# A change to a kernel

A Trainium2 kernel in raw Bass. Each change is traced through the code before it is run; then its result is given, and at the end why.

## The inputs

The reference program's inputs, by name, type and shape:

~~~text
L0_attn_x: float32 [4, 512, 256]
L0_attn_Wx: float32 [512, 256]
L0_attn_Wz: float32 [512, 256]
L0_attn_WB: float32 [8192, 256]
L0_attn_WC: float32 [8192, 256]
L0_attn_Wdt: float32 [64, 256]
L0_attn_Wlam: float32 [64, 256]
L0_attn_Wth: float32 [4096, 256]
L0_attn_A_log: float32 [64]
L0_attn_Bn_w: float32 [128]
L0_attn_Cn_w: float32 [128]
L0_attn_B_bias: float32 [64, 128]
L0_attn_C_bias: float32 [64, 128]
L0_attn_Wout: float32 [256, 512]
L0_ffn_Wr: float32 [64, 256]
L0_ffn_Wg: float32 [64, 256, 96]
L0_ffn_Wu: float32 [64, 256, 96]
L0_ffn_Wd: float32 [64, 96, 256]
~~~

## The kernel

This version passes the check below. Parts that the changes do not touch are left out, as marked.

~~~python
from contextlib import ExitStack, nullcontext
import numpy as np
import concourse.bass as bass
from concourse import mybir
F32 = mybir.dt.float32
F32R = mybir.dt.float32r
I32, U32 = mybir.dt.int32, mybir.dt.uint32
ALU = mybir.AluOpType
ACT = mybir.ActivationFunctionType
AX_X = mybir.AxisListType.X
P = 128
BATCH, SEQ, D = 4, 512, 256
SG = 2
KD = D // P
NE, NI, TOPK = 64, 96, 8
# ... lines 16 to 25 stand in the diff
NC = SEQ // CL
DIN = NH * HP
KI = DIN // P
UN = 4
# ... lines 30 to 36 left out
class Signal:
    def __init__(self, every, ctx, nc, name, ahead=0, unit=1):
        self.sem, self.first, self.unit = ctx.enter_context(nc.semaphore(name)), 1 + ahead, unit
        every.append(self)
    def at(self, n):
        return n * self.unit + self.first
def split_matmul(e, dst, pairs, start, stop):
    n, c, ins = len(pairs) * 3, 0, None
    for (ah, al), (mh, ml) in pairs:
        for a, m in ((ah, mh), (al, mh), (ah, ml)):
            ins = e.matmul(dst, a, m, start=start and c == 0, stop=stop and c == n - 1,
# ... lines 48 to 50 left out
def build(nc, x_in, w_gu, w_down, w_router, w_att, w_x, w_z, w_dtl, w_dth, a_log, w_out, bias_in, norm_w_in,
          rank_in, ident_in, cst_in, out):
    with ExitStack() as ctx:
        signals = []
        def ev(name, ahead=0):
            return Signal(signals, ctx, nc, name, ahead)
# ... lines 57 to 62 left out
        bank = [ctx.enter_context(nc.psum_tensor(f"bank{i}", [P, SEQ], F32)) for i in range(8)]
        sb = sb_in(ctx)
# ... lines 65 to 72 left out
        wr_sb = sb("wr_sb", [P, KD, NE])
# ... lines 74 to 79 left out
        cst = sb("cst", [P, at_col])
        constant = lambda n: cst[:, CST[n][0]:CST[n][0] + CST[n][1]]
        one_hot = constant("one_hot")
        before, every = sb("before", [P, P], F32R), sb("every", [P, P], F32R)
# ... lines 84 to 90 stand in the diff
            sb = sb_in(ffn_ctx)
            wgu = sb("wgu", [P, NE, KD, NI2])
# ... lines 93 to 99 stand in the diff
            rank_raw = xt[1][:, :, :].rearrange("p t d -> p (t d)")[:, 0:2 * P + 2]
            xg = [xh[:, :, :].bitcast(F32).rearrange("p k (b d) -> p (k b) d", d=D), xl[:, :, :].bitcast(F32).rearrange("p k (b d) -> p (k b) d", d=D),
                  sb("xg2", [P, 4, D])]
            slot, nth, fourth = (sb(n, [P, RT * TOPK]) for n in ("slot", "nth", "fourth"))
            wd = [sb(f"wd{i}", [NI, D]) for i in range(NWD)]
# ... lines 105 to 107 left out
            ys = [sb(f"ys{i}", [P, 4, D]) for i in range(NYS)]
            acc = [sb(f"acc{i}", [P, D]) for i in range(2)]
            with ExitStack() as route_ctx:
                sb = sb_in(route_ctx)
                xn1, xc1, sq1 = (sb(n, [P, KD, SEQ]) for n in ("xn1", "xc1", "sq1"))
# ... lines 113 to 119 stand in the diff
        xbc = [sb(f"xbc{i}", [P, 4, SEQ]) for i in range(4)]
        rot = [sb(f"rot{i}", [P, 4, SEQ]) for i in range(2)]
        tmp = sb("tmp", [P, 4, SEQ])
        cs_sn = [sb(f"cs_sn{i}", [P, 2, SEQ]) for i in range(2)]
# ... lines 124 to 139 left out
        wb_raw, th_raw = keep[:, 0:4, :].rearrange("p t d -> p (t d)"), sb("th_raw", [P, D])
        acc4, ykq = keep[:, 4:8, :], sb("ykq", [P, D])
        stage = [ykq, th_raw]
# ... lines 143 to 155 left out
        one, cum = sb("one", [P, 1]), sb("cum", [P, SEQ])
        ones = one[:, :].to_broadcast([P, SEQ])
# ... lines 158 to 172 left out
        row_dram = nc.dram_tensor("row_dram", [NP, 2, ROWW], F32, kind="Internal").ap()
        rr_dram = [nc.dram_tensor(f"rr_dram{i}", [8, SEQ], F32, kind="Internal").ap() for i in range(2)]
        a_const, a_x = arr("a_const"), arr("a_x")
        a_wgu, a_out = arr("a_wgu"), arr("a_out")
        a_zf, a_sc = [arr(f"a_zf{i}") for i in range(NH2)], soft("a_sc")
        a_sp = [soft(f"a_sp{i}") for i in range(2)]
        a_xg, a_wd, a_ys = ([arr(f"{n}{i}") for i in range(c)] for n, c in (("a_xg", NXG), ("a_wd", NWD), ("a_ys", NYS)))
        a_yk = [soft(f"a_yk{i}") for i in range(TOPK)]
# ... lines 181 to 183 left out
        e_lg, e_sub, e_ex, e_chain, e_mask, e_rank, e_tc, e_row = (
            ev(n) for n in "e_lg e_sub e_ex e_chain e_mask e_rank e_tc e_row".split())
        e_idx, e_owner, e_w8, e_xtT, e_xt = (ev(n) for n in "e_idx e_owner e_w8 e_xtT e_xt".split())
        e_xgT, e_xe, e_gu, e_sl, e_hh, e_hTm, e_hT, e_dn, e_ys = (
# ... lines 188 to 194 left out
        def stream(s):
            if isinstance(s, int):
                return lambda k: xs[:, s, k, :]
            return lambda k: xs[:, bass.ds(s, 1), k, :].rearrange("p a t -> p (a t)")
        e_rb = ev("e_rb")
        LN_TILES = [(xc, sq, xn, xh, xl, std, rstd, bank[2], bank[3]),
                    (xc1, sq1, xn1, None, None, std1, rstd1, bank[4], bank[5])]
        def layernorm_pe(e, r, streams):
# ... lines 203 to 213 left out
            for r, x, xc, sq, xn, h, l, std, rstd, mb, vb in runs:
                e.wait_ge(e_rstd.sem, e_rstd.at(r + 1))
                for t in range(TT):
                    ins = e.matmul(mb[:, t * P:(t + 1) * P], rstd[:, t:t + 1].to_broadcast([P, P]), ident[:, :], start=True, stop=True)
                ins.then_inc(e_rb.sem, 1)
        def layernorm_dve(e, r, streams, b=None):
            runs = [(r + i, x) + LN_TILES[i] for i, x in enumerate(streams)]
            for r, x, xc, sq, xn, h, l, std, rstd, mb, vb in runs:
                e.wait_ge(e_mean.sem, e_mean.at(r + 1))
                for k in range(KD):
                    ins = e.tensor_tensor(xc[:, k, :], x(k), mb[:, :], ALU.subtract)
# ... lines 225 to 228 left out
            for r, x, xc, sq, xn, h, l, std, rstd, mb, vb in runs:
                e.wait_ge(e_rb.sem, e_rb.at(r + 1))
                for k in range(KD):
                    e.tensor_tensor(xn[:, k, 0:SEQ], xc[:, k, :], mb[:, :], ALU.mult).then_inc(e_xn.sem, 1)
            for r, x, xc, sq, xn, h, l, std, rstd, mb, vb in runs if b is not None else ():
                for k in range(KD):
                    e.wait_ge(e_xh.sem, e_xh.at(KD * b + k + 1))
                    e.tensor_tensor(l[:, k, :], xn[:, k, 0:SEQ], h[:, k, :].bitcast(F32), ALU.subtract).then_inc(e_xl.sem, 1)
        def layernorm_act(e, r, streams, b=None):
# ... lines 238 to 242 left out
                e.wait_ge(e_var.sem, e_var.at(r + 1))
                e.activation(std[:, :], vb[:, 0:TT], ACT.Sqrt, bias=eps_ln[:, 0:1]).then_inc(e_std.sem, 1)
            for r, x, xc, sq, xn, h, l, std, rstd, mb, vb in runs if b is not None else ():
# ... lines 246 to 252 stand in the diff
        xTb, gub, hTb, dnb, aTb = bank[0:2], bank[2:4], bank[4], bank[5:7], bank[7]
        half_streams = lambda h: [stream(h * SG + s) for s in range(SG)]
        per_half = lambda a, h, n: a[:, h * n:h * n + n] if isinstance(h, int) else a[:, bass.ds(h * n, n)]
        def route_pe(e, g, h, r):
            e.wait_ge(e_xt.sem, e_xt.at(4 * g))
            e.wait_ge(e_owner.sem, e_owner.at(g))
            layernorm_pe(e, r, half_streams(h))
            for s in range(SG):
                x = (xn, xn1)[s]
                e.wait_ge(e_xn.sem, e_xn.at(KD * (r + s + 1)))
                for t in range(TT):
                    for k in range(KD):
                        ins = e.matmul(lgb[:, (s * TT + t) * NE:(s * TT + t + 1) * NE], x[:, k, t * P:(t + 1) * P], wr_sb[:, k, :],
# ... lines 266 to 276 left out
            for t in range(RT - 1):
                n = RT - 1 - t
                e.matmul(rkb[:, (t + 1) * NE:].rearrange("p (t n) -> p t n", n=NE), every[:, :],
                         chosen[:, t, :].unsqueeze(1).to_broadcast([P, n, NE]), start=False, stop=t == RT - 2, skip_group_check=True)
            for t in range(RT):
                ins = e.matmul(cntb, every[:, :], chosen[:, t, :], start=t == 0, stop=t == RT - 1)
            ins.then_inc(e_rank.sem, 1)
            e.wait_ge(e_tc.sem, e_tc.at(g + 1))
            e.transpose(rowb, ecol[:, 0:1], ident[:, :]).then_inc(e_row.sem, 1)
        def route_act(e, g, h, r):
            layernorm_act(e, r, half_streams(h))
            e.wait_ge(e_sub.sem, e_sub.at(g + 1))
            e.activation(ex[:, :, :], lg[:, :, :], ACT.Exp).then_inc(e_ex.sem, 1)
# ... lines 290 to 299 stand in the diff
                slots = slot8[:, :, k:k + 1].to_broadcast([P, RT, NE])
                ins = e.tensor_tensor(ex[:, :, :], lg[:, :, :], slots, ALU.is_equal)
            elif i % 3 == 1:
                ins = e.scalar_tensor_tensor(ex[:, :, :], ex[:, :, :], 0.5, comb[:, :, :], ALU.mult, ALU.mult)
            else:
                ins = e.tensor_reduce(per_half(w8, h, RT)[:, :, k], ex[:, :, :], AX_X, ALU.add)
            ins.then_inc(e_mt.sem, 1)
            e.wait_ge(e_mt.sem, e_mt.at(g * 3 * TOPK + i + 1))
        def route_dve(e, g, h, r):
            n = [0]
            def step(ins, alone=False):
                ins.then_inc(e_chain.sem, 1)
                n[0] += 1
                e.wait_ge(e_chain.sem, e_chain.at(g * CHAIN + n[0]))
                if alone:
                    e.nop(nofuse=True)
            layernorm_dve(e, r, half_streams(h))
            logits = lgb[:, 0:RT * NE].rearrange("p (t n) -> p t n", t=RT)
            wide = lambda a: a[:, :].unsqueeze(2).to_broadcast([P, RT, NE])
            per_expert = lambda a: a[:, :].unsqueeze(1).to_broadcast([P, RT, NE])
            e.wait_ge(e_lg.sem, e_lg.at(SG * (g + 1)))
            step(e.tensor_reduce(lmax[:, :], logits, AX_X, ALU.max))
            e.tensor_tensor(lg[:, :, :], logits, wide(lmax), ALU.subtract).then_inc(e_sub.sem, 1)
            e.wait_ge(e_ex.sem, e_ex.at(g + 1))
            e.nop(nofuse=True)
            for t in range(RT):
                ins = e.max(top[:, t, :], ex[:, t, :])
            step(ins, True)
            for t in range(RT):
                ins = e.match_replace(rest[:, t, :], top[:, t, :], ex[:, t, :], -1.0)
            step(ins)
            e.tensor_scalar(chosen[:, :, :], rest[:, :, :], 0.0, None, ALU.is_lt).then_inc(e_mask.sem, 1)
            step(e.scalar_tensor_tensor(comb[:, :, :], rest[:, :, :], 0.0, ex[:, :, :], ALU.is_lt, ALU.mult))
            step(e.tensor_reduce(wsum[:, :], comb[:, :, :], AX_X, ALU.add))
            step(e.reciprocal(wrec[:, :], wsum[:, :]))
# ... lines 335 to 348 stand in the diff
            step(ins)
            step(e.tensor_scalar(slot[:, :], slot8[:, :, :].rearrange("p t k -> p (t k)"), -1.0, None, ALU.add))
            for part, rows in ((nth, P), (fourth, 4 * P)):
                step(e.tensor_scalar(part[:, :], slot[:, :], 1.0 / rows, -0.5 + 0.5 / rows, ALU.mult, ALU.add))
                step(e.tensor_scalar(part[:, :], part[:, :], MAGIC, None, ALU.add))
                step(e.tensor_scalar(part[:, :], part[:, :], -MAGIC, None, ALU.add))
            step(e.tensor_scalar(fourth[:, :], fourth[:, :], 4.0 * P - 4.0, None, ALU.mult))
# ... lines 356 to 362 stand in the diff
                    owner_dve(e, g, h)
            if h == 1:
                owner_dve(e, g, h)
            e.nop(nofuse=True).then_inc(e_w8.sem, 1)
            assert n[0] <= CHAIN
            for _ in range(CHAIN - n[0]):
                e.sem_inc(e_chain.sem, 1)
        GI = {0: 0, 2: 1, 3: 2}
        def scattered(e, h, c):
            if h == 1:
                e.wait_ge(a_sc.sem, a_sc.at(RT * TOPK * (c + 1)))
            for i in range(2 if h == 0 else 0):
                e.wait_ge(a_sp[i].sem, a_sp[i].at(RT * TOPK // 2 * (c + 1)))
        def scatter_pool(e, g, t):
            h = g % NH2
# ... lines 378 to 399 stand in the diff
            e.wait_ge(a_yk[k].sem, a_yk[k].at(u + 1))
            if k == 0:
                if u >= 2:
                    e.wait_ge(e_aT.sem, e_aT.at(u - 1))
                e.tensor_scalar(acc[u % 2][:, :], yk[:, k, :], w, None, ALU.mult).then_inc(e_cm.sem, 1)
            else:
                e.wait_ge(e_cm.sem, e_cm.at(u * TOPK + k))
                e.scalar_tensor_tensor(acc[u % 2][:, :], yk[:, k, :], w, acc[u % 2][:, :], ALU.mult, ALU.add).then_inc(e_cm.sem, 1)
        def token_pe(e, g, t):
            u = GI[g] * RT + t
            e.wait_ge(e_cm.sem, e_cm.at((u + 1) * TOPK))
            e.wait_ge(e_xo.sem, e_xo.at(u))
            for m in range(KD):
                ins = e.transpose(aTb[:, m * P:(m + 1) * P], acc[u % 2][:, m * P:(m + 1) * P], ident[:, :])
            ins.then_inc(e_aT.sem, 1)
        def token_dve(e, g, t):
# ... lines 416 to 426 stand in the diff
                if n % 4 == 0:
                    e.wait_ge(a_xg[f % NXG].sem, a_xg[f % NXG].at(f // NXG + 1))
                if B + n >= 2:
                    e.wait_ge(e_xe.sem, e_xe.at(B + n - 1))
                for k in range(KD):
                    ins = e.transpose(xTb[n % 2][:, k * P:(k + 1) * P], xg[f % NXG][:, n % 4, k * P:(k + 1) * P], ident[:, :])
                ins.then_inc(e_xgT.sem, 1)
            def gate_up(n, v):
                e.wait_ge(e_xe.sem, e_xe.at(B + n + 1))
# ... lines 436 to 442 stand in the diff
                e.wait_ge(e_hh.sem, e_hh.at(B + n + 1))
                e.wait_ge(e_hT.sem, e_hT.at(B + n))
                e.transpose(hTb[0:NI, 0:P], hh[n % 2][:, :], ident[:, :]).then_inc(e_hTm.sem, 1)
            def down(n):
                e.wait_ge(e_hT.sem, e_hT.at(B + n + 1))
                e.wait_ge(a_wd[n % NWD].sem, a_wd[n % NWD].at((B + n) // NWD + 1))
# ... lines 449 to 454 stand in the diff
            v = owners(0)
            x_in_feature_rows(0)
            for n in range(LB + 2):
                if n + 1 < LB:
                    x_in_feature_rows(n + 1)
                if n < LB:
                    gate_up(n, v[n % 4])
                if 0 <= n - 1 < LB:
                    h_in_rows(n - 1)
                if n >= 2:
# ... lines 465 to 473 stand in the diff
                e.wait_ge(e_xgT.sem, e_xgT.at(B + n + 1))
# ... lines 475 to 488 stand in the diff
                e.wait_ge(e_sl.sem, e_sl.at(B + n + 1))
                if B + n >= 2:
                    e.wait_ge(e_hTm.sem, e_hTm.at(B + n - 1))
                e.tensor_tensor(hh[n % 2][:, :], sg[n % 2][:, :], gub[n % 2][:, NI:NI2], ALU.mult).then_inc(e_hh.sem, 1)
            def hidden_rows(n):
                e.wait_ge(e_hTm.sem, e_hTm.at(B + n + 1))
# ... lines 495 to 546 stand in the diff
            load_down(1, v[1])
            if c == 0:
                e.wait_ge(e_w8.sem, e_w8.at(NH2))
            load_x(0)
            load_x(1)
            for n in range(LB + 4):
                if n + 2 < LB:
# ... lines 554 to 558 left out
                if n % 4 == 0 and n + 8 < LB:
                    load_x(n // 4 + 2)
        def ffn_pe(e, c, r):
# ... lines 562 to 564 left out
            for t in range(RT if c else 0):
                token_pe(e, NH2 * c + 1, t)
# ... lines 567 to 570 left out
        def ffn_dve(e, c, r):
# ... lines 572 to 574 left out
            for t in range(RT if c else 0):
                for k in range(TOPK):
                    combine_dve(e, NH2 * c + 1, t, k)
                token_dve(e, NH2 * c + 1, t)
# ... lines 579 to 593 stand in the diff
                e.dma_start(wgu[:, n], w_gu[:, n]).then_inc(a_wgu.sem, 16)
            if c == 0:
                zero_fill_sp(e, 1, 1)
            blocks_sp(e, c)
        e_gc, e_ic, e_az, e_tk, e_xst = (ev(n) for n in "e_gc e_ic e_az e_tk e_xst".split())
        a_gk = soft("a_gk")
        gathers = lambda b: isinstance(b, int)
        def index_pool(e, n, q, j, first):
            c = bass.ds(first + q, 1) if not isinstance(first + q, int) else slice(first + q, first + q + 1)
            e.tensor_copy(ic[j % 2][:, :], idx[:, c]).then_inc(e_ic.sem, 1)
            e.wait_ge(e_ic.sem, e_ic.at(n + 1))
            e.nop(nofuse=True)
        def gather_turn_pool(e, b, n, q, j):
# ... lines 607 to 613 stand in the diff
            c = RT * TOPK + b * NP + q
            w = w[:, c:c + 1] if isinstance(c, int) else w[:, bass.ds(c, 1)]
            acc = acc4[:, tile, :].rearrange("p a d -> p (a d)")
            e.wait_ge(e_az.sem, e_az.at(b + 1))
            e.wait_ge(a_gk.sem, a_gk.at(n + 1))
            e.nop(nofuse=True)
            e.scalar_tensor_tensor(acc, ykq[:, :], w, acc, ALU.mult, ALU.add).then_inc(e_gc.sem, 1)
# ... lines 621 to 627 left out
        def tokens_dve(e, b):
            e.wait_ge(e_tk.sem, e_tk.at(b + 1))
            for i in range(2):
                x = xs[:, SG + b, :, i * 2 * P:(i + 1) * 2 * P].rearrange("p m (t c) -> p m t c", t=2)
                e.tensor_tensor(x, x, bank[6 + i][:, :].rearrange("p (t m c) -> p m t c", t=2, m=KD), ALU.add)
        def stage_act(e, b, n, q, it, j):
            tile = (b - SG) * TT + (it >> 1)
            e.wait_ge(a_sp[j % 2].sem, a_sp[j % 2].at(RT * TOPK // 2 + (b - SG) * (NP // 2) + it * 2 + j // 2))
            e.nop(nofuse=True)
            e.activation(stage[j % 2][:, :], keep[:, bass.ds(tile, 1), :].rearrange("p a d -> p (a d)"), ACT.Copy).then_inc(e_xst.sem, 1)
        def scatter_turn_pool(e, b, n, q, it, j):
            e.wait_ge(a_sp[j % 2].sem, a_sp[j % 2].at(RT * TOPK // 2 + (b - SG) * (NP // 2) + it * 2 + j // 2))
            e.nop(nofuse=True)
# ... lines 641 to 653 stand in the diff
        a_wb, a_th = [arr(f"a_wb{i}") for i in range(2)], [arr(f"a_th{i}") for i in range(2)]
        a_aw, a_tw = arr("a_aw"), arr("a_tw")
        a_wbr, a_thr = arr("a_wbr"), arr("a_thr")
        a_wst, a_tst = [arr(f"a_wst{i}") for i in range(2)], [arr(f"a_tst{i}") for i in range(2)]
        e_wbh, e_wbs, e_thh, e_ths = (ev(n) for n in "e_wbh e_wbs e_thh e_ths".split())
        is_first = lambda b: isinstance(b, int) and b == 0
        pair_of = lambda a, q: a[q] if isinstance(q, int) else a[bass.ds(q, 1)].rearrange(
            "a p w -> (a p) w" if len(a.shape) == 3 else "a p h w -> (a p) h w")
        e_th, e_tu, e_cum = ev("e_th", 1), ev("e_tu"), ev("e_cum")
        e_rnd, e_nfr, e_afr, e_cs = ev("e_rnd"), ev("e_nfr"), ev("e_afr"), ev("e_cs")
        e_xb, e_xcc = ev("e_xb"), ev("e_xcc", 2)
        e_t, e_R, e_D, e_xw, e_xp = ev("e_t", 6), ev("e_R"), ev("e_D"), ev("e_xw"), ev("e_xp")
        e_G, e_M, e_bte, e_bt = ev("e_G"), ev("e_M", 1), ev("e_bte"), ev("e_bt", 4)
        e_S, e_sm, e_H, e_Y, e_yev = ev("e_S", 1), ev("e_sm"), ev("e_H", 2), ev("e_Y", 3), ev("e_yev")
        e_pj, e_X, e_sqs, e_ssm, e_sr = ev("e_pj", 4), ev("e_X", 2), ev("e_sqs", 2), ev("e_ssm", 2), ev("e_sr")
        e_rl, e_p1, e_p2, e_p3, e_p4, e_p5, e_pc = (ev(n) for n in "e_rl e_p1 e_p2 e_p3 e_p4 e_p5 e_pc".split())
        e_z, e_sz, e_yT, e_gt, e_o = (ev(n) for n in "e_z e_sz e_yT e_gt e_o".split())
        W = [bank[4], bank[5], bank[6], bank[7]]
# ... lines 672 to 677 left out
        def prep_pe(e, b, r):
# ... lines 679 to 702 left out
            e.nop(nofuse=True)
# ... lines 704 to 708 left out
        def prep_act(e, b):
# ... lines 710 to 727 left out
            e.activation(neg_a[:, :], neg_a[:, :], ACT.Copy, scale=-1.0).then_inc(e_pc.sem, 1)
# ... lines 729 to 738 left out
            src = W[2][CL:P, :].rearrange("p (k a q) -> p k q a", k=NC, a=2)
            e.activation(decay_t[CL:P, :, :, :], src, ACT.Copy).then_inc(e_p3.sem, 1)
# ... lines 741 to 747 left out
        def prep_dve(e, b):
            n = [0]
            def step(ins):
                ins.then_inc(e_pd.sem, 1)
                n[0] += 1
                e.wait_ge(e_pd.sem, e_pd.at(b * PREP_STEPS + n[0]))
# ... lines 754 to 771 left out
            e.scalar_tensor_tensor(dth, W[0][0:NH, :], 0.0, sp_l[0:NH, 0, :], ALU.max, ALU.add).then_inc(e_p6.sem, 1)
# ... lines 773 to 786 left out
            e.tensor_copy(end_rows[:, :, 1:NC], ends.unsqueeze(1).to_broadcast([NH, 32, NC - 1])).then_inc(e_p4.sem, 1)
# ... lines 788 to 798 left out
            for t in range(TT):
                e.wait_ge(e_p2.sem, e_p2.at(TT * b + t + 1))
                src = xbanks[t][:, :].rearrange("p (n d) -> p n d", n=NH)
# ... lines 802 to 829 left out
        def wb_high_act(e, q, j, stored):
# ... lines 831 to 837 left out
            e.activation(wb[j % 2][:, 0, :], wb_raw[:, :], ACT.Copy).then_inc(e_wbh.sem, 1)
        def wb_low_dve(e, q, j):
            e.wait_ge(e_wbh.sem, e_wbh.at(q + 1))
            e.tensor_tensor(wb[j % 2][:, 1, :], wb_raw[:, :], wb[j % 2][:, 0, :].bitcast(F32), ALU.subtract).then_inc(e_wbs.sem, 1)
        def th_high_act(e, q, j, stored):
# ... lines 843 to 849 left out
            e.activation(th[j % 2][:, 0, :], th_raw[:, :], ACT.Copy).then_inc(e_thh.sem, 1)
        def th_low_dve(e, q, j):
            e.wait_ge(e_thh.sem, e_thh.at(q + 1))
            e.tensor_tensor(th[j % 2][:, 1, :], th_raw[:, :], th[j % 2][:, 0, :].bitcast(F32), ALU.subtract).then_inc(e_ths.sem, 1)
        def attn_load_sp(e, b):
            wb_load_sp(e, b, 0, 0)
            th_load_sp(e, b, 0, 0)
            for dst, src in ((wx_sb, w_x), (wdtl_sb, w_dtl), (wdth_sb, w_dth),
                             (bias, bias_in), (norm_w, norm_w_in), (neg_a, a_log)):
                e.dma_start(dst[:], src).then_inc(a_aw.sem, 16)
# ... lines 860 to 876 left out
        def prep_sp(e, b):
            e.wait_ge(e_p4.sem, e_p4.at(b + 1))
            e.nop(nofuse=True)
            for a in range(2):
# ... lines 881 to 883 left out
                for kp in range(2):
                    dst = row_dram[:, kp, SEQ + a * (SEQ // 2):SEQ + (a + 1) * (SEQ // 2)]
                    s4 = hrow[r, SEQ:2 * SEQ].rearrange("p (t k c) -> p t k c", t=TT, k=2)
                    e.dma_start(dst.rearrange("q (t c) -> q t c", t=TT), s4[:, :, kp, :]).then_inc(a_roww.sem, 16)
# ... lines 888 to 893 left out
        def row_sp(e, dst, q, cols, sem):
            for a in range(2):
                src = row_dram[q] if isinstance(q, int) else row_dram[bass.ds(q, 1)].rearrange("a r w -> (a r) w")
                half = slice(CL * a, CL * a + CL)
                e.dma_start(dst[half, :], src[a:a + 1, cols].to_broadcast([CL, cols.stop - cols.start])).then_inc(sem, 16)
# ... lines 899 to 912 left out
        def T_dve1(e, m, j, cnt):
            e.wait_ge(e_th.sem, e_th.at(m + 1))
            e.wait_ge(a_dt[j % 2].sem, a_dt[j % 2].at(2 * cnt))
            e.scalar_tensor_tensor(W[2][:, :], W[2][:, :], float(1 / (2 * np.pi)), dt_bc[j % 2][:, :], ALU.mult, ALU.mult).then_inc(e_tu.sem, 1)
            e.wait_ge(e_tu.sem, e_tu.at(m + 1))
            e.wait_ge(e_nfr.sem, e_nfr.at(m))
            e.tensor_tensor_scan(cum[:, :], ones, W[2][:, :], 0.0, ALU.mult, ALU.add).then_inc(e_cum.sem, 1)
        def T_dve2(e, m, j):
# ... lines 921 to 923 left out
            e.scalar_tensor_tensor(nfr[:, :], W[2][:, :], MAGIC, cum[:, :], ALU.subtract, ALU.subtract).then_inc(e_nfr.sem, 1)
# ... lines 925 to 947 left out
        def ss_pe(e, m, j):
            if j % 2 == 0:
                e.wait_ge(e_sr.sem, e_sr.at(m // 2 if isinstance(m, int) else m >> 1))
# ... lines 951 to 966 left out
        def A_dve(e, m, types):
            for ty in types:
                e.wait_ge(e_X.sem, e_X.at(4 * m + 2 * ty + 2))
                e.wait_ge(e_ssm.sem, e_ssm.at(2 * (m - 1) + ty + 1))
                e.tensor_tensor(sqs[:, ty, :], XBANK[1][:, :], sqt[:, ty, :], ALU.add).then_inc(e_sqs.sem, 1)
# ... lines 972 to 980 left out
        def R_sp(e, gm, par, cnt):
# ... lines 982 to 993 left out
            for a in range(2):
                src = rr_dram[par].rearrange("(g a) t -> a g t", a=2)[a:a + 1]
                e.dma_start(rr_bc[par][CL * a:CL * a + CL, :, :], src.to_broadcast([CL, 4, SEQ])).then_inc(a_rr[par].sem, 16)
        def F_dve1(e, n, j, cnt):
# ... lines 998 to 1001 left out
            for ty, dst in ((0, e_xb), (1, e_xcc)):
                r = rr_bc[par][:, (j % 2) * 2 + ty, :]
                both = xbc[j][:, 2 * ty:2 * ty + 2, :]
                e.tensor_tensor(both, both, r.unsqueeze(1).to_broadcast([P, 2, SEQ]), ALU.mult).then_inc(dst.sem, 1)
        def F_dve2(e, n, j, cnt):
# ... lines 1007 to 1009 left out
            e.tensor_tensor_scan(dk, constant("shift_mask"), al_bc[j % 2][:, :], 0.0, ALU.add, ALU.mult).then_inc(e_D.sem, 1)
# ... lines 1011 to 1014 left out
            e.scalar_tensor_tensor(xwp[p2][:, :].rearrange("p (c w) -> p c w", w=PW), dend, constant("last_row"),
                                             x1p[j][:, :].rearrange("p (c w) -> p c w", w=PW), ALU.add, ALU.mult).then_inc(e_xw.sem, 1)
        def F_dve3(e, n, j, q, types):
# ... lines 1018 to 1022 left out
            X, R = xbc[j], rot[j % 2]
# ... lines 1024 to 1038 left out
        def own_pool(e, n, q):
# ... lines 1040 to 1043 left out
            e.tensor_tensor(blocks(own), constant("diag_mask").unsqueeze(1).to_broadcast([P, 2 * TT, CL]), r.unsqueeze(2).to_broadcast([P, 2 * TT, CL]), ALU.mult).then_inc(e_own.sem, 1)
        def D_pool(e, n, j):
            e.wait_ge(e_own.sem, e_own.at(n + 1))
            e.wait_ge(e_xw.sem, e_xw.at(n + 1))
            e.tensor_tensor(dks[j % 2], dks[j % 2], own, ALU.add).then_inc(e_Dp.sem, 1)
# ... lines 1049 to 1057 left out
        def K1_pe(e, p, j, with_F, with_T):
# ... lines 1059 to 1062 left out
            for a in range(2):
                dst, h = W[3 if a == 0 else 0], slice(CL * a, CL * a + CL)
# ... lines 1065 to 1077 left out
        def K_act(e, p, j):
            for eo in range(2):
                e.wait_ge(e_bte.sem, e_bte.at(2 * p + eo + 1))
                e.wait_ge(e_S.sem, e_S.at(p))
                e.activation(btr[:, eo, :], W[1 + eo][:, :], ACT.Copy).then_inc(e_bt.sem, 1)
# ... lines 1083 to 1104 left out
        def K_dve2(e, p, j, cnt):
# ... lines 1106 to 1108 left out
            e.tensor_tensor(v(st_in), v(W[3][:, 0:256]),
                                      constant("head_mask").unsqueeze(2).unsqueeze(3).to_broadcast([P, 4, HP, NC - 1]), ALU.mult).then_inc(e_sm.sem, 1)
            e.wait_ge(e_sm.sem, e_sm.at(p + 1))
            e.wait_ge(a_end[j % 4].sem, a_end[j % 4].at(2 * cnt))
            e.tensor_tensor_scan(st[:, :], end_bc[j % 4][:, :], st_in, 0.0, ALU.mult, ALU.add).then_inc(e_H.sem, 1)
# ... lines 1114 to 1131 left out
        def Y_dve(e, p, q4, n, nfr_done):
# ... lines 1133 to 1139 left out
            e.tensor_tensor(y4(ytmp), y4(YB[CL:P, :]), dec, ALU.mult).then_inc(e_ym.sem, 1)
# ... lines 1141 to 1415 left out
        def tail_dve(e, b, s):
            e.wait_ge(e_Y.sem, e_Y.at((b + 1) * NP))
            for f in range(KI):
                e.wait_ge(e_sz.sem, e_sz.at(KI * b + f + 1))
                e.wait_ge(e_yT.sem, e_yT.at(KI * b + f + 1))
                e.tensor_tensor(gated[:, f, :], silu_z[f], bank[f][:, :], ALU.mult).then_inc(e_gt.sem, 1)
# ... lines 1422 to 1431 left out
        def start_signals(e, n):
            for v in signals[n::5]:
                if v.first:
                    e.sem_inc(v.sem, v.first)
# ... lines 1436 to 1458 left out
        def _(e):
# ... lines 1460 to 1463 left out
            e.activation(col[:, :], rank_raw[:, 2 * P:], ACT.Copy).then_inc(e_init.sem, 1)
# ... lines 1465 to 1479 left out
        def _(e):
            start_signals(e, 2)
            e.memset(mean_w[:, :], 1.0 / D)
# ... lines 1483 to 1485 left out
            e.memset(half_pi[:, :], float(np.pi / 2))
# ... lines 1487 to 1498 left out
        def _(e):
            start_signals(e, 3)
            e.memset(xg[2][:, :, :], 0.0)
# ... lines 1502 to 1515 left out
                    end_phase(e, b + 1 + scan // SG)
            ffn_dve(e, 1, LNF + BATCH)
            end_phase(e, BATCH + 2)
# ... lines 1519 to 1525 stand in the diff
            e.dma_start(cst[:, :], cst_in).then_inc(a_const.sem, 16)
            for s in range(BATCH):
                e.dma_start(xs[:, s], seq_of(x_in, s)).then_inc(a_x.sem, 16)
# ... lines 1529 to 1549 left out
def arrays_of(a):
# ... lines 1551 to 1554 left out
    def tiles(w, eo):
        w = w.reshape(NP, 2, -1, eo, D).transpose(0, 3, 4, 1, 2).reshape(NP, eo, KD, P, P)
# ... lines 1557 to 1602 left out
~~~

## The check

Each version is built for the chip and then run in the instruction-level simulator with its race detector on. The run must end, and the outputs must be finite and agree with the reference within bounds. A version can fail by a data race, a semaphore race, a deadlock, NaN or inf, wrong values, a read of memory that it has not written, or a refusal by the build. The simulator fills memory that was never written with NaN and refuses most reads of bytes that still belong to an earlier tile.

## Change 1, to the kernel above

~~~diff
--- before.py
+++ after.py
@@ -16,10 +16,11 @@
 TT = SEQ // P
 RT = SG * TT
 NH2 = BATCH // SG
-NBK = 2 * NE
+NRB = 2 * NE
+LB = NRB + NE
 NXG, NWD, NYS = 3, 4, 3
 NI2 = 2 * NI
-SLOTS = NBK * P
+SLOTS = LB * P
 NH, HP, NS = 64, 8, 128
 NP = NH // 2
 CL = 64
@@ -84,7 +85,10 @@
         col = sb("col", [P, 2])
         idx = sb("idx", [P, NH2 * RT * TOPK], U32)
         w8 = sb("w8", [P, NH2 * RT, TOPK])
-        owner = sb("owner", [1, NH2 * NBK], I32)
+        owner = sb("owner", [1, NRB], I32)
+        need = sb("need", [1, NE // 4], I32)
+        rest0 = sb("rest0", [P, NE])
+        full0, own0 = sb("full0", [P, 1]), sb("own0", [P, 1])
         keep = sb("keep", [P, RT, D])
         ic = [sb(f"ic{i}", [P, 1], U32) for i in range(2)]
         with ExitStack() as ffn_ctx:
@@ -93,7 +97,9 @@
             std1, rstd1 = sb("std1", [P, TT]), sb("rstd1", [P, TT])
             lmax, wsum, wrec = sb("lmax", [P, RT]), sb("wsum", [P, RT]), sb("wrec", [P, RT])
             top, slot8 = sb("top", [P, RT, TOPK]), sb("slot8", [P, RT, TOPK])
-            nblk, cumb, base, past = (sb(n, [P, NE]) for n in ("nblk", "cumb", "base", "past"))
+            nblk, cumb, base, past, delta, limit, part_of = (
+                sb(n, [P, NE]) for n in ("nblk", "cumb", "base", "past", "delta", "limit", "part_of"))
+            needf = sb("needf", [1, NE // 4])
             ecol = sb("ecol", [P, 1])
             xt = [keep, sb("xt1", [P, RT, D])]
             yk = keep
@@ -113,7 +119,7 @@
                 lg, ex, rest = (sb(n, [P, RT, NE]) for n in ("lg", "ex", "rest"))
                 comb = rest
                 chosen = sb("chosen", [P, RT, NE], F32R)
-        xd, yd = ([nc.dram_tensor(f"{n}{i}", [SLOTS, D], F32, kind="Internal").ap() for i in range(NH2)] for n in ("xd", "yd"))
+        xd, yd = (nc.dram_tensor(n, [SLOTS, D], F32, kind="Internal").ap() for n in ("xd", "yd"))
         watt_dram = nc.dram_tensor("watt_dram", [NP, P, 2, ATW], F32R, kind="Internal").ap().bitcast(F32)
         attn_ctx = ctx
         sb = sb_in(attn_ctx)
@@ -246,7 +252,7 @@
                 for k in range(KD):
                     e.wait_ge(e_xn.sem, e_xn.at(KD * r + k + 1))
                     e.activation(h[:, k, :], xn[:, k, 0:SEQ], ACT.Copy).then_inc(e_xh.sem, 1)
-        CHAIN = 36
+        CHAIN = 46
         pe_regs, sp_regs = [], []
         lgb, rkb, cntb, rowb = bank[0], bank[1], bank[0][:, 0:NE], bank[0][0:1, P:2 * P]
         xtb = [bank[6], bank[7], bank[2], bank[3]]
@@ -290,10 +296,10 @@
             for p in range(4):
                 e.wait_ge(e_xtT.sem, e_xtT.at(4 * g + p + 1))
                 e.activation(xt[h][:, 2 * p:2 * p + 2, :].rearrange("p t d -> p (t d)"), xtb[p][:, :], ACT.Copy).then_inc(e_xt.sem, 1)
-        e_mt = ev("e_mt")
+        e_mt, e_sct = ev("e_mt"), ev("e_sct")
         def owner_dve(e, g, h):
             e.wait_ge(e_row.sem, e_row.at(g + 1))
-            e.tensor_scalar(per_half(owner, h, NBK), rowb, float(NE - 1), None, ALU.min).then_inc(e_owner.sem, 1)
+            e.tensor_scalar(owner[:, :], rowb, float(NE - 1), None, ALU.min).then_inc(e_owner.sem, 1)
         def match_dve(e, g, h, i):
             k = i // 3
             if i % 3 == 0:
@@ -335,14 +341,40 @@
             step(e.tensor_tensor(comb[:, :, :], comb[:, :, :], wide(wrec), ALU.mult))
             e.wait_ge(e_rank.sem, e_rank.at(g + 1))
             e.wait_ge(e_mask.sem, e_mask.at(g + 1))
-            step(e.tensor_scalar(nblk[:, :], cntb, 1.0 / P, 0.5 - 1.0 / (2 * P), ALU.mult, ALU.add))
+            step(e.tensor_tensor_scan(part_of[:, :], col[:, 1:2].to_broadcast([P, NE]), col[:, 1:2].to_broadcast([P, NE]),
+                                      float(NRB - 1), ALU.mult, ALU.add))
+            if h == 0:
+                step(e.tensor_scalar(nblk[:, :], cntb, 1.0 / P, -0.5 + 1.0 / (2 * P), ALU.mult, ALU.add))
+            else:
+                step(e.scalar_tensor_tensor(nblk[:, :], cntb, -float(P), rest0[:, :], ALU.add, ALU.add))
+                step(e.tensor_scalar(nblk[:, :], nblk[:, :], 0.0, None, ALU.max))
+                step(e.tensor_scalar(nblk[:, :], nblk[:, :], 1.0 / P, 0.5 - 1.0 / (2 * P), ALU.mult, ALU.add))
             step(e.tensor_scalar(nblk[:, :], nblk[:, :], MAGIC, None, ALU.add))
             step(e.tensor_scalar(nblk[:, :], nblk[:, :], -MAGIC, None, ALU.add))
             step(e.tensor_tensor_scan(cumb[:, :], col[:, 1:2].to_broadcast([P, NE]), nblk[:, :], 0.0, ALU.mult, ALU.add))
-            step(e.tensor_tensor(base[:, :], cumb[:, :], nblk[:, :], ALU.subtract))
-            step(e.tensor_scalar(base[:, :], base[:, :], float(P), 1.0, ALU.mult, ALU.add))
+            if h == 0:
+                step(e.scalar_tensor_tensor(rest0[:, :], nblk[:, :], -float(P), cntb, ALU.mult, ALU.add))
+                step(e.tensor_scalar(limit[:, :], nblk[:, :], float(P), None, ALU.mult))
+                step(e.tensor_scalar(full0[:, :], cumb[:, NE - 1:NE], 1.0, None, ALU.mult))
+                step(e.tensor_tensor(base[:, :], cumb[:, :], nblk[:, :], ALU.subtract))
+                step(e.tensor_tensor(delta[:, :], part_of[:, :], cumb[:, :], ALU.subtract))
+                step(e.tensor_scalar(base[:, :], base[:, :], float(P), 1.0, ALU.mult, ALU.add))
+                step(e.tensor_scalar(delta[:, :], delta[:, :], float(P), None, ALU.mult))
+                step(e.tensor_scalar(needf[:, :], part_of[0:1, 3:NE:4], full0[0:1, 0:1], float(NRB - 1), ALU.subtract, ALU.is_gt))
+                e.tensor_scalar(need[:, :], needf[:, :], 1.0, float(e_sct.at(2 * (g // NH2) + 1)), ALU.mult, ALU.add)
+            else:
+                step(e.tensor_scalar(limit[:, :], rest0[:, :], -1.0, float(P), ALU.mult, ALU.add))
+                step(e.tensor_scalar(cumb[:, :], cumb[:, :], full0[:, 0:1], None, ALU.add))
+                step(e.tensor_tensor(delta[:, :], cumb[:, :], nblk[:, :], ALU.subtract))
+                step(e.scalar_tensor_tensor(base[:, :], part_of[:, :], float(P), rest0[:, :], ALU.mult, ALU.add))
+                step(e.scalar_tensor_tensor(delta[:, :], delta[:, :], -1.0, part_of[:, :], ALU.add, ALU.subtract))
+                step(e.tensor_scalar(base[:, :], base[:, :], 1.0, None, ALU.add))
+                step(e.tensor_scalar(delta[:, :], delta[:, :], float(P), None, ALU.mult))
             ranks = rkb[:, :].rearrange("p (t n) -> p t n", t=RT)
+            step(e.tensor_tensor(ex[:, :, :], ranks, per_expert(limit), ALU.is_ge))
+            step(e.tensor_tensor(ex[:, :, :], ex[:, :, :], per_expert(delta), ALU.mult))
             step(e.tensor_tensor(lg[:, :, :], ranks, per_expert(base), ALU.add))
+            step(e.tensor_tensor(lg[:, :, :], lg[:, :, :], ex[:, :, :], ALU.add))
             step(e.tensor_tensor(lg[:, :, :], lg[:, :, :], chosen[:, :, :].bitcast(F32), ALU.mult), True)
             for t in range(RT):
                 ins = e.max(slot8[:, t, :], lg[:, t, :])
@@ -356,7 +388,11 @@
             step(e.scalar_tensor_tensor(fourth[:, :], nth[:, :], 1.0 - 4.0 * P, fourth[:, :], ALU.mult, ALU.add))
             e.scalar_tensor_tensor(per_half(idx, h, RT * TOPK), slot[:, :], 4.0, fourth[:, :], ALU.mult, ALU.add).then_inc(e_idx.sem, 1)
             step(e.tensor_scalar(past[:, :], cumb[:, :], col[:, 0:1], None, ALU.is_le))
-            e.tensor_reduce(ecol[:, :], past[:, :], AX_X, ALU.add).then_inc(e_tc.sem, 1)
+            step(e.tensor_reduce(ecol[:, :], past[:, :], AX_X, ALU.add))
+            if h == 0:
+                e.scalar_tensor_tensor(own0[:, :], ecol[:, :], float(NE), ecol[:, :], ALU.is_lt, ALU.mult).then_inc(e_tc.sem, 1)
+            else:
+                e.tensor_tensor(ecol[:, :], ecol[:, :], own0[:, :], ALU.max).then_inc(e_tc.sem, 1)
             for i in range(3 * TOPK if h == 0 else 0):
                 match_dve(e, g, h, i)
                 if i == 2:
@@ -378,22 +414,20 @@
             if t == 0:
                 e.wait_ge(e_idx.sem, e_idx.at(g + 1))
                 e.wait_ge(e_xt.sem, e_xt.at(4 * (g + 1)))
-                e.wait_ge(a_zf[h].sem, a_zf[h].at(8))
+                e.wait_ge(a_zf[h].sem, a_zf[h].at(8 - 4 * h))
             for k in range(TOPK):
                 c = (h * RT + t) * TOPK + k
-                if h == 1:
-                    e.wait_ge(e_hh.sem, e_hh.at((g - 1) * NBK + (t * TOPK + k) * 7 // 4))
-                e.indirect_dma_start(xd[h], bass.IndirectOffsetOnAxis(idx[:, c:c + 1], 0), xt[h][:, t, :], None).then_inc((a_sp[k % 2] if h == 0 else a_sc).sem, 16)
+                e.indirect_dma_start(xd, bass.IndirectOffsetOnAxis(idx[:, c:c + 1], 0), xt[h][:, t, :], None).then_inc((a_sp[k % 2] if h == 0 else a_sc).sem, 16)
         def gather_pool(e, g, t):
             h, v = g % NH2, GI[g]
             if t == 0:
                 for i in range(NYS):
-                    e.wait_ge(a_ys[i].sem, a_ys[i].at((NBK // 4 * (g + 1) - i + NYS - 1) // NYS))
+                    e.wait_ge(a_ys[i].sem, a_ys[i].at((LB // 4 * (g // NH2) + (NRB if h == 0 else LB) // 4 - i + NYS - 1) // NYS))
                 scattered(e, 0, g // NH2)
             for k in range(TOPK):
                 c = (h * RT + t) * TOPK + k
                 e.wait_ge(e_cm.sem, e_cm.at((v * RT + t - 1) * TOPK + k + 1 if v + t else 0))
-                e.indirect_dma_start(yk[:, k, :], None, yd[h], bass.IndirectOffsetOnAxis(idx[:, c:c + 1], 0)).then_inc(a_yk[k].sem, 16)
+                e.indirect_dma_start(yk[:, k, :], None, yd, bass.IndirectOffsetOnAxis(idx[:, c:c + 1], 0)).then_inc(a_yk[k].sem, 16)
         def combine_dve(e, g, t, k):
             h, u = g % NH2, GI[g] * RT + t
             w = w8[:, h * RT + t, k:k + 1]
@@ -416,11 +450,16 @@
             u, s, c = GI[g] * RT + t, (g % NH2) * SG + t // TT, slice(t % TT * P, t % TT * P + P)
             e.wait_ge(e_aT.sem, e_aT.at(u + 1))
             e.tensor_tensor(xs[:, s, :, c], xs[:, s, :, c], aTb[:, 0:D].rearrange("p (m c) -> p m c", m=KD), ALU.add).then_inc(e_xo.sem, 1)
-        LB = NH2 * NBK
+        part = lambda n: n - NE if NE <= n < NRB else None
+        listed = lambda n: n if n < NE else n - NE
+        group = lambda q: q if q < NE // 4 else q + NE // 4 if q < NRB // 4 else q - NE // 4
+        tile_end = lambda t: NRB + LATE + TOPK * (t + 1)
         def blocks_pe(e, c):
             B = c * LB
             def owners(n):
-                e.load(pe_regs, owner[0:1, n:n + 4])
+                if part(n) is not None:
+                    return [part(n) + i for i in range(4)]
+                e.load(pe_regs, owner[0:1, listed(n):listed(n) + 4])
                 return [e.snap(v, min_val=0, max_val=NE - 1) for v in pe_regs]
             def x_in_feature_rows(n):
                 f = (B + n) // 4
@@ -436,7 +475,7 @@
                 if B + n >= 2:
                     e.wait_ge(e_hh.sem, e_hh.at(B + n - 1))
                 for k in range(KD):
-                    w = wgu[:, bass.ds(v, 1), k, :].rearrange("p a c -> p (a c)")
+                    w = wgu[:, v, k, :] if isinstance(v, int) else wgu[:, bass.ds(v, 1), k, :].rearrange("p a c -> p (a c)")
                     ins = e.matmul(gub[n % 2][:, 0:NI2], xgT[n % 2][:, k, :], w, start=k == 0, stop=k == KD - 1)
                 ins.then_inc(e_gu.sem, 1)
             def h_in_rows(n):
@@ -449,6 +488,7 @@
                 if B + n >= 2:
                     e.wait_ge(e_ys.sem, e_ys.at(B + n - 1))
                 e.matmul(dnb[n % 2][:, 0:D], hT[n % 2][:, :], wd[n % NWD][:, :], start=True, stop=True).then_inc(e_dn.sem, 1)
+            e.wait_ge(e_owner.sem, e_owner.at(NH2 * (c + 1)))
             e.wait_ge(e_w8.sem, e_w8.at(NH2 * (c + 1)))
             e.wait_ge(e_xt.sem, e_xt.at(4 * NH2 * (c + 1)))
             e.wait_ge(a_wgu.sem, a_wgu.at(4 * (c + 1)))
@@ -465,9 +505,11 @@
                     down(n - 2)
                 if n % 4 == 3 and n + 1 < LB:
                     v = owners(n + 1)
-                if n % 16 == 8 and n > NBK + 16:
-                    token_pe(e, NH2 * c, (n - NBK) // 16 - 1)
-            token_pe(e, NH2 * c, RT - 1)
+                for t in range(RT - 2):
+                    if n == tile_end(t) + 3:
+                        token_pe(e, NH2 * c, t)
+            for t in range(RT - 2, RT):
+                token_pe(e, NH2 * c, t)
         def blocks_act(e, c):
             B = c * LB
             def feature_rows(n):
@@ -475,14 +517,25 @@
                 if B + n >= 2:
                     e.wait_ge(e_gu.sem, e_gu.at(B + n - 1))
                 e.activation(xgT[n % 2][:, :, :].rearrange("p k c -> p (k c)"), xTb[n % 2][:, 0:D], ACT.Copy).then_inc(e_xe.sem, 1)
-            feature_rows(0)
-            for n in range(LB):
-                if n + 1 < LB:
-                    feature_rows(n + 1)
+            def gate(n):
                 e.wait_ge(e_gu.sem, e_gu.at(B + n + 1))
                 if B + n >= 2:
                     e.wait_ge(e_hh.sem, e_hh.at(B + n - 1))
                 e.activation(sg[n % 2][:, :], gub[n % 2][:, 0:NI], ACT.Silu).then_inc(e_sl.sem, 1)
+            def y_out(n):
+                e.wait_ge(e_dn.sem, e_dn.at(B + n + 1))
+                f = (B + n) // 4
+                if n % 4 == 0:
+                    e.wait_ge(a_ys[f % NYS].sem, a_ys[f % NYS].at(f // NYS))
+                e.activation(ys[f % NYS][:, n % 4, :], dnb[n % 2][:, 0:D], ACT.Copy).then_inc(e_ys.sem, 1)
+            feature_rows(0)
+            for n in range(LB + 2):
+                if n + 1 < LB:
+                    feature_rows(n + 1)
+                if n < LB:
+                    gate(n)
+                if n >= 2:
+                    y_out(n - 2)
         def blocks_dve(e, c):
             B = c * LB
             def hidden(n):
@@ -495,52 +548,54 @@
                 if B + n >= 2:
                     e.wait_ge(e_dn.sem, e_dn.at(B + n - 1))
                 e.tensor_copy(hT[n % 2][:, :], hTb[0:NI, 0:P]).then_inc(e_hT.sem, 1)
-            def y_out(n):
-                e.wait_ge(e_dn.sem, e_dn.at(B + n + 1))
-                f = (B + n) // 4
-                if n % 4 == 0:
-                    e.wait_ge(a_ys[f % NYS].sem, a_ys[f % NYS].at(f // NYS))
-                e.tensor_copy(ys[f % NYS][:, n % 4, :], dnb[n % 2][:, 0:D]).then_inc(e_ys.sem, 1)
             for n in range(LB + 2):
                 if n < LB:
                     hidden(n)
                 if 0 <= n - 1 < LB:
                     hidden_rows(n - 1)
-                if n >= 2:
-                    y_out(n - 2)
                 if 4 <= n < 4 + 3 * TOPK:
                     match_dve(e, NH2 * c + 1, 1, n - 4)
-                t = (n - NBK - LATE) // 16
-                if n >= NBK + LATE and n % 2 == 1 and n < LB:
-                    combine_dve(e, NH2 * c, t, (n - LATE) % 16 // 2)
-                if n % 16 == 10 and n > NBK + 16:
-                    token_dve(e, NH2 * c, (n - NBK) // 16 - 1)
-            for k in range(TOPK - LATE // 2, TOPK):
-                combine_dve(e, NH2 * c, RT - 1, k)
+                i = n - NRB - LATE
+                if 0 <= i and n < LB:
+                    combine_dve(e, NH2 * c, i // TOPK, i % TOPK)
+                for t in range(RT - 2):
+                    if n == tile_end(t) + 5:
+                        token_dve(e, NH2 * c, t)
+            token_dve(e, NH2 * c, RT - 2)
+            for i in range(LB - NRB - LATE, RT * TOPK):
+                combine_dve(e, NH2 * c, i // TOPK, i % TOPK)
             token_dve(e, NH2 * c, RT - 1)
-        LATE = 4
+        LATE = 8
         by_four = lambda a, m: a[4 * P * m:4 * P * (m + 1), :].rearrange("(p b) d -> p (b d)", b=4)
         def blocks_sp(e, c):
             B = c * LB
             def owners(n):
-                e.load(sp_regs, owner[0:1, n:n + 4])
-                return [e.snap(v, min_val=0, max_val=NE - 1) for v in sp_regs]
+                if part(n) is not None:
+                    return [part(n) + i for i in range(4)]
+                e.load(sp_regs[0:4], owner[0:1, listed(n):listed(n) + 4])
+                return [e.snap(v, min_val=0, max_val=NE - 1) for v in sp_regs[0:4]]
             def load_x(q):
-                h, m, r = q // (NBK // 4), q % (NBK // 4), B // 4 + q
-                if m == 0:
-                    scattered(e, h, c)
+                r = B // 4 + q
+                if q == 0:
+                    scattered(e, 0, c)
+                if q < NE // 4:
+                    e.load(sp_regs[4:5], need[0:1, q:q + 1])
+                    e.wait_ge(e_sct.sem, e.snap(sp_regs[4], min_val=e_sct.at(2 * c + 1), max_val=e_sct.at(2 * c + 2)))
+                    e.nop(nofuse=True)
+                if q == NE // 4:
+                    e.wait_ge(e_sct.sem, e_sct.at(2 * c + 2))
                 if r >= NXG:
                     e.wait_ge(e_xgT.sem, e_xgT.at(4 * (r - NXG + 1)))
-                e.dma_start(xg[r % NXG][:, :, :].rearrange("p b d -> p (b d)"), by_four(xd[h], m)).then_inc(a_xg[r % NXG].sem, 16)
+                e.dma_start(xg[r % NXG][:, :, :].rearrange("p b d -> p (b d)"), by_four(xd, group(q))).then_inc(a_xg[r % NXG].sem, 16)
             def load_down(n, v):
                 if B + n >= NWD:
                     e.wait_ge(e_dn.sem, e_dn.at(B + n - NWD + 1))
-                e.dma_start(wd[n % NWD][:, :], w_down[bass.ds(v, 1), :, :].rearrange("a i d -> (a i) d")).then_inc(a_wd[n % NWD].sem, 16)
+                e.dma_start(wd[n % NWD][:, :], w_down[v] if isinstance(v, int) else w_down[bass.ds(v, 1), :, :].rearrange("a i d -> (a i) d")).then_inc(a_wd[n % NWD].sem, 16)
             def store_y(q):
-                h, m, r = q // (NBK // 4), q % (NBK // 4), B // 4 + q
+                r = B // 4 + q
                 e.wait_ge(e_ys.sem, e_ys.at(4 * (r + 1)))
-                e.dma_start(by_four(yd[h], m), ys[r % NYS][:, :, :].rearrange("p b d -> p (b d)")).then_inc(a_ys[r % NYS].sem, 16)
-            e.wait_ge(a_zf[1].sem, a_zf[1].at(8))
+                e.dma_start(by_four(yd, group(q)), ys[r % NYS][:, :, :].rearrange("p b d -> p (b d)")).then_inc(a_ys[r % NYS].sem, 16)
+            e.wait_ge(a_zf[1].sem, a_zf[1].at(4))
             e.wait_ge(e_owner.sem, e_owner.at(NH2 * (c + 1)))
             v = owners(0)
             load_down(0, v[0])
@@ -579,15 +634,18 @@
         def ffn_pool(e, c):
             for t in range(RT if c == 0 else 0):
                 scatter_pool(e, NH2 * c, t)
+            e.sem_inc(e_sct.sem, 1)
             for t in range(RT):
                 scatter_pool(e, NH2 * c + 1, t)
+            scattered(e, 1, c)
+            e.sem_inc(e_sct.sem, 1)
             for t in range(RT):
                 gather_pool(e, NH2 * c, t)
             for t in range(RT if c else 0):
                 gather_pool(e, NH2 * c + 1, t)
             if c == 0:
                 for i in range(NYS):
-                    e.wait_ge(a_ys[i].sem, a_ys[i].at((NBK // 4 * NH2 - i + NYS - 1) // NYS))
+                    e.wait_ge(a_ys[i].sem, a_ys[i].at((LB // 4 - i + NYS - 1) // NYS))
         def ffn_sp(e, c):
             for i in range(4):
                 n = slice(i * NE // 4, (i + 1) * NE // 4)
@@ -607,7 +665,7 @@
             e.wait_ge(e_gc.sem, e_gc.at(n))
             e.nop(nofuse=True)
             index_pool(e, n, q, j, RT * TOPK + b * NP)
-            e.indirect_dma_start(ykq[:, :], None, yd[1], bass.IndirectOffsetOnAxis(ic[j % 2][:, 0:1], 0)).then_inc(a_gk.sem, 16)
+            e.indirect_dma_start(ykq[:, :], None, yd, bass.IndirectOffsetOnAxis(ic[j % 2][:, 0:1], 0)).then_inc(a_gk.sem, 16)
         def gather_turn_dve(e, b, n, q, it, j):
             tile = bass.ds(it >> 1, 1) if not isinstance(it, int) else slice(it >> 1, (it >> 1) + 1)
             w = w8[:, :, :].rearrange("p t k -> p (t k)")
@@ -641,13 +699,14 @@
             index_pool(e, n, q, j, (b - SG) * NP)
             e.wait_ge(e_xst.sem, e_xst.at(n - SG * NP + 1))
             e.nop(nofuse=True)
-            e.indirect_dma_start(xd[0], bass.IndirectOffsetOnAxis(ic[j % 2][:, 0:1], 0), stage[j % 2][:, :], None).then_inc(a_sp[j % 2].sem, 16)
+            e.indirect_dma_start(xd, bass.IndirectOffsetOnAxis(ic[j % 2][:, 0:1], 0), stage[j % 2][:, :], None).then_inc(a_sp[j % 2].sem, 16)
         def zero_fill_sp(e, h, w):
-            n = SLOTS // P // 8
-            for i in range(8):
-                dst = xd[h].rearrange("(p b) d -> p (b d)", p=P)[:, i * n * D:(i + 1) * n * D]
-                src = xg[2][:, 0:w, :].rearrange("p a d -> p (a d)").unsqueeze(1).to_broadcast([P, n // w, w * D])
-                e.dma_start(dst.rearrange("p (b d) -> p b d", d=w * D), src).then_inc(a_zf[h].sem, 16)
+            n = NE // 4
+            for first in ((0, NRB) if h == 0 else (NE,)):
+                rows = xd[first * P:(first + NE) * P, :].rearrange("(p b) d -> p (b d)", p=P)
+                for i in range(4):
+                    src = xg[2][:, 0:w, :].rearrange("p a d -> p (a d)").unsqueeze(1).to_broadcast([P, n // w, w * D])
+                    e.dma_start(rows[:, i * n * D:(i + 1) * n * D].rearrange("p (b d) -> p b d", d=w * D), src).then_inc(a_zf[h].sem, 16)
         a_r1, a_r2, a_roww = arr("a_r1"), arr("a_r2"), arr("a_roww")
         a_rr = [arr(f"a_rr{i}") for i in range(2)]
         a_dt, a_al, a_end = [arr(f"a_dt{i}") for i in range(2)], [arr(f"a_al{i}") for i in range(2)], [arr(f"a_end{i}") for i in range(4)]
@@ -1519,7 +1578,7 @@
         @block.sync
         def _(e):
             start_signals(e, 4)
-            sp_regs.extend(e.alloc_register(f"sp_owner{i}") for i in range(4))
+            sp_regs.extend(e.alloc_register(n) for n in ("sp_owner0", "sp_owner1", "sp_owner2", "sp_owner3", "sp_need"))
             e.dma_start(rank_raw[:, :], rank_in).then_inc(a_const.sem, 16)
             e.dma_start(ident[:, :], ident_in).then_inc(a_const.sem, 16)
             e.dma_start(wr_sb[:, :, :], w_router).then_inc(a_const.sem, 16)
~~~

### Trace

1. Hunks in order.
   - Constants: `NRB` = 128, `LB` = 192, `SLOTS` = 24576.
   - Buffers: `owner` shrinks to [1,128]. New are `need`, `rest0`, `full0`, `own0`, `delta`, `limit`, `part_of`, `needf`.
   - DRAM: `xd` and `yd` become single tensors.
   - `CHAIN` 46, new semaphore `e_sct`, new slot arithmetic in `route_dve`.
   - Pool: `e_hh` throttle removed, gather waits renumbered, `e_sct` increments added.
   - PE, ACT, DVE: block order, `y_out` moved to ACT, combine schedule with `LATE` 8.
   - SP: register wait on `need`, group mapping, zero fill in 64-block parts, a fifth register.

2. Slot arithmetic, half 0. `part_of` scans from 127 with multiplier and addend `col[:, 1:2]`, which the old `cumb` scan used as ones, so `part_of[e]` = 128+e. Floor: count 128 gives 1-0.5+0.0039, rounding to 1; 127 gives 0.496, rounding to 0. `rest0` = count-128·nblk. A rank below `limit` lands at (cumb-nblk)·128+rank. Past it, `delta` = (128+e-cumb)·128 gives (128+e)·128+rank-limit, the expert's part block. Full blocks of half 0 number at most 8192/128 = 64.

3. Half 1. `nblk` = ceil(max(0, cnt+rest0-128)/128): an excess of 1 gives 0.5039, so 1, and 0 gives 0.496, so 0. `limit` = 128-rest0. Below it the slot is part·128+rest0+rank. Above it `delta` = (start-1-part)·128 gives start·128+rank-limit, with start = cumb+full0-nblk. Per expert the blocks outside the part block are max(`nblk` of half 0, ceil(T/128)-1), at most T/128, so the sum is at most 128 and fits [0,128). Values up to 24576 are exact in fp32.

4. Is the owner row right? Half 0 keeps `own0` = count of cumb ≤ p, or 0 where that count is 64. PE transposes `ecol` unmasked there, but `owner` is rewritten by half 1 before SP or PE reads it: both wait `e_owner.at(NH2 * (c + 1))`. In half 1, for p < full0 every cumb exceeds p, so the maximum leaves `own0`. `ecol` is rewritten by half 1 only after half 0's `owner_dve` waited `e_row`, so PE has read it.

5. Chain count. Common steps: seven, then `part_of` makes 8. Half 0 reaches 20 at `needf`, half 1 reaches 21. Five on ranks, then `slot8`, `slot`, six roundings, two on `fourth`, `past`, `ecol`: 37 and 38, under 46. Every new read of a value written just before is preceded by its `step`. The instructions on `cntb` and `ranks` take one PSUM tensor each, which VectorE allows.

6. `need` carries no increment of its own. Does SP read it too early? Group q needs half 1 when 128+4q+3-full0 > 127, that is when slot block 4q+3 ≥ full0, which is the right test. The write is followed on VectorE by many instructions, and `e_owner` comes from a later one; the Trainium skill's PSUM page states the VectorE queue is strict FIFO, and a held chain of completion waits stands between. `needf` was stepped.

7. `e_sct` values. Start 1; `at(1)` = 2 after the first Pool increment, `at(2)` = 3 after `scattered(e, 1, c)`. `need` is 2 or 3 for c = 0, 4 or 5 for c = 1, matching `min_val` and `max_val`. The first increment does not show that half 0 landed, but `load_x(0)` calls `scattered(e, 0, c)` on SP itself, waiting both `a_sp`. The second increment follows Pool's wait on all `a_sc`. Past the start value one engine increments and values only rise, so no wait is met by a foreign increment.

8. Which rows overlap in the shared `xd`? Zero fill for h = 0 covers blocks 0-63 and 128-191 in eight DMAs, matching `8 - 4 * h` = 8; h = 1 covers 64-127 in four. Each `rows` view has 64 blocks per partition row, four times 16. Half 0 scatters never touch 64-127, so they may overlap h = 1's fill. Half 1 scatters start at full0 or in unused part rows; SP loads early only groups wholly below full0. Groups for q 16..31 wait `at(2 * c + 2)`. By index the rows are disjoint. A detector that took an indirect transfer as the whole tensor would object. The passing code already kept many scatters into one `xd[h]` in flight, and that is support.

9. `yd`. Half 0 tokens live in physical 0-63 and 128-191, processed as n 0..127; `group(16)` = 32, `group(31)` = 47, `group(32)` = 16. The gather waits for 32 stored groups: slots 0, 1, 2 give 11, 11, 10. Stores running beside it go to physical 64-127. Half 1 gathers wait 48 or 96 groups. 48 divides by `NYS`, so slot numbering persists in the second pass.

10. Owners: n 64..127 give integers 0..63, used by the integer branches of `wgu` and `w_down`; n = 128 loads `owner[64:68]`, n = 188 loads 124..127. `sp_regs[0:4]` keeps the owner loads off `sp_need`. Lines 554-558, with the calls of `load_down` and `store_y`, are left out.

11. ACT takes `y_out`. At n it does `feature_rows(n+1)`, `gate(n)`, `y_out(n-2)`. `y_out(n-2)` needs PE `down(n-2)` in PE trip n, which needs `hidden_rows(n-2)` from DVE trip n-1 and `y_out(n-4)` from ACT trip n-2. PE `gate_up(n)` needs `feature_rows(n)` from ACT trip n-1, issued before that trip's `gate`. No cycle. Bank reuse of `dnb` still waits `e_ys`; `ys` reuse waits `a_ys`.

12. Combine. The first is at DVE n = 136. Tile t ends at 143+8t; `token_pe` is at PE 147+8t, `token_dve` at 149+8t. DVE (2,0) at 152 needs `e_aT` of tile 0, issued at PE 147, before `gate_up(152)` that DVE `hidden(152)` already required. `token_pe(t)` needs `token_dve(t-1)` at 141+8t, earlier than the `hidden(145+8t)` that `gate_up(147+8t)` required. Last in loop: `token_pe(5)` at 187, `token_dve(5)` at 189, combine i = 55 at 191, tile 6 complete. After it: PE 6, DVE 6, combines 56..63, PE 7, DVE 7, each with its input already issued.

13. Can DVE at 136 starve the gather? Stopped there it has done `hidden(136)` and `hidden_rows(135)`, so PE finishes `down(135)` and ACT copies block 127 at trip 129. SP's `load_down` waits allow it up to about trip 136, so group 31 can be stored unless the unseen store line lies later than that. Pool's scatters of half 1 no longer wait on `e_hh`, so no loop returns through them.

14. Lifetimes. `rest0`, `full0`, `own0` and `need` sit outside `ffn_ctx` and survive between the halves. `part_of`, `limit`, `delta` are recomputed in each half before use. `ffn_ctx` grows by 832 bytes a partition; the total cannot be formed.

15. Weighing. No fault follows from the printed lines. The riskiest access is SP's load of low `xd` groups beside half 1's scatters, closed by `e.wait_ge(e_sct.sem, e.snap(sp_regs[4], ...))` together with the `needf` test. What remains is how the race detector bounds indirect transfers, and the space. The forecast is a pass.

Verdict before the run: it passes the check (chance of passing: 75 in 100).

### Result

The version was refused by the build.

~~~text
loaded_wait: it waits on a semaphore against a value that is loaded from memory and that nothing bounds; a chip waits for ever on a negative one: load it with value_load(min_val=, max_val=), which asserts them, or wait against max(value, 0): ['SP_SP_sp_need_snap_30658', 'SP_SP_sp_need_snap_30664', 'SP_SP_sp_need_snap_30675', 'SP_SP_sp_need_snap_30713', 'SP_SP_sp_need_snap_30755', 'SP_SP_sp_need_snap_30797', 'SP_SP_sp_need_snap_30839', 'SP
~~~

## Trying a fix

The build rejects waits whose count is loaded from memory without a bound; its list of `SP_SP_sp_need_snap_...` names is cut. The names point to `load_x`. For each q below `NE // 4` = 16, SP loads `need` at q into `sp_regs[4]`, which is `sp_need`, and `e.wait_ge(e_sct.sem, e.snap(sp_regs[4], ...))` waits on that. The arguments of `snap` state 2 and 3 for c = 0, 4 and 5 for c = 1, but as the build treats them they check nothing. VectorE's arithmetic does give those values, yet a negative one would hang the chip. The change's register wait set this off. A repair that keeps this wait must clamp the value at zero or assert the range at the load. `value_load` does so and keeps the early loads, which a fixed wait would lose. The printed owner snaps only index tensors.

~~~diff
--- before.py
+++ after.py
@@ -580,6 +580,6 @@
                     scattered(e, 0, c)
                 if q < NE // 4:
-                    e.load(sp_regs[4:5], need[0:1, q:q + 1])
-                    e.wait_ge(e_sct.sem, e.snap(sp_regs[4], min_val=e_sct.at(2 * c + 1), max_val=e_sct.at(2 * c + 2)))
+                    ready = e.value_load(need[0:1, q:q + 1], min_val=e_sct.at(2 * c + 1), max_val=e_sct.at(2 * c + 2))
+                    e.wait_ge(e_sct.sem, ready)
                     e.nop(nofuse=True)
                 if q == NE // 4:
@@ -1579,5 +1579,5 @@
         def _(e):
             start_signals(e, 4)
-            sp_regs.extend(e.alloc_register(n) for n in ("sp_owner0", "sp_owner1", "sp_owner2", "sp_owner3", "sp_need"))
+            sp_regs.extend(e.alloc_register(f"sp_owner{i}") for i in range(4))
             e.dma_start(rank_raw[:, :], rank_in).then_inc(a_const.sem, 16)
             e.dma_start(ident[:, :], ident_in).then_inc(a_const.sem, 16)
~~~

The range is asserted where the value is loaded, as the message asks, and `need` holds only 2 or 3, then 4 or 5, so the assertion holds. The fifth named register goes, since `value_load` supplies its own. The risks are the registers that 16 such loads per pass take, the exact form of the call, and faults the refusal hid: the detector's view of indirect scatters beside SP's loads of `xd`, and SBUF space. Chance of passing: 66 in 100.

The patched version passed the check.

The run confirms that asserting the range of `need` at the load removes the refusal, and that the forecast's risks, registers, the detector's view of `xd` and SBUF space, did not come true under this check; the patched version was not run on a chip. The patch cures the fault for the check and gives up nothing of the change: the early group loads stay. The removal of `sp_need` was not tested alone.

## Why change 1 failed

The rule comes from the message: a wait target loaded from memory must be bounded by `value_load(min_val=, max_val=)`, "which asserts them", or by `max(value, 0)`. Limits given to `e.snap` do not count as such a bound. Before the change, the printed waits took targets built from Python numbers or loop counters, so none of them raised the question.

On a chip. The build refuses this version, so no program exists and nothing reaches a chip.

The trace in hindsight. Step 7 stopped short. It computed the values of `need` correctly and noted that they match `min_val` and `max_val`, which is true, but it did not ask whether limits on `e.snap` bound a wait target. Step 15 is the false one. It said that no fault follows from the printed lines and forecast a pass, and it named the `e.snap(sp_regs[4], ...)` wait as the line that closes the riskiest access, when that line is the refused one.

Steps 6 and 7 asked whether the value was right and timely. No step asked whether a target read by `e.load` is a legal operand of `wait_ge`. The owner registers also pass through `e.load` and `e.snap`, but their uses that can be seen are indices such as `bass.ds(v, 1)`, never semaphore targets.

The patched version keeps the wait on `need` and passes, so the ordering that steps 6 and 7 argued for met no objection from the check. The counts hold on recount: 37 and 38 chain steps in step 5, and combines ending at i = 55 inside the loop in step 12.

To carry over. When a change makes a semaphore wait depend on a value loaded from memory, check that the value is bounded by an asserting load or a clamp at zero. By this message, `min_val` and `max_val` on `snap` are not enough, even where the arithmetic that writes the value is right.
